# A change to a kernel

A Trainium2 kernel in raw Bass. Each change is traced through the code before it is run; then its result is given, and at the end why.

## The inputs

From the reference program:

~~~python
kernel_name = 'mk_adaln_d1_jaxref_r4_2f674a'
~~~

The reference program's inputs, by name, type and shape:

~~~text
L0_attn_inputs_q: float32 [4, 2048, 256]
L0_attn_Wq: float32 [256, 256]
L0_attn_bq: float32 [256]
L0_attn_Wk: float32 [256, 256]
L0_attn_bk: float32 [256]
L0_attn_Wv: float32 [256, 256]
L0_attn_bv: float32 [256]
L0_attn_Wo: float32 [256, 256]
L0_attn_bo: float32 [256]
L0_ffn_wqkv: float32 [2, 256, 1536]
L0_ffn_q_scale: float32 [2, 64]
L0_ffn_k_scale: float32 [2, 64]
L0_ffn_wo: float32 [2, 512, 256]
L0_ffn_ln_g: float32 [2, 256]
L0_ffn_ln_b: float32 [2, 256]
L0_ffn_w1: float32 [2, 256, 1364]
L0_ffn_b1: float32 [2, 1364]
L0_ffn_w2: float32 [2, 682, 256]
L0_ffn_b2: float32 [2, 256]
L0_c: float32 [4, 256]
L0_wmod: float32 [256, 1536]
~~~

## The kernel

This version passes the check below. Parts that the changes do not touch are left out, as marked.

~~~python
from contextlib import ExitStack, contextmanager
import concourse.bass as bass
from concourse import mybir
ALU = mybir.AluOpType
ACT = mybir.ActivationFunctionType
AXX = mybir.AxisListType.X
F32 = mybir.dt.float32
F32R = mybir.dt.float32r
BF16 = mybir.dt.bfloat16
P = 128
B, S, D = 4, 2048, 256
DC = D // P
G = 512
TPG = G // P
# ... lines 15 to 18 left out
H, DH = 8, 64
INNER = H * DH
PAIRS = H // 2
# ... lines 22 to 35 left out
def cleared_semaphores(nc):
    taken = []
    def take(name):
        taken.append(nc.alloc_semaphore(name=name))
        return taken[-1]
    yield take
    nc.clear_and_free_semaphores(taken)
    nc.all_engine_barrier()
def setup_program(nc, ctx, dram, keep):
    with ExitStack() as own:
# ... lines 46 to 105 left out
        def _(dve):
# ... lines 107 to 112 left out
            nc.vector.tensor_copy(c_rep[:, :, :, :], c_act[:, :, :].unsqueeze(3).to_broadcast([P, DC, B, P])).then_inc(rep_done, 1)
# ... lines 114 to 121 left out
            for v, sg in ((keep["garow"][:, :, :], row_sign[:, :, :]), (modv[:, 5 * DC:6 * DC, :], sign[:, :, :])):
                chained(nc.vector.tensor_scalar(sg, v, 0.0, 2.0, ALU.is_ge, ALU.mult))
                chained(nc.vector.tensor_scalar(sg, sg, -1.0, None, ALU.add))
                chained(nc.vector.tensor_tensor(v, v, sg, ALU.mult))
                chained(nc.vector.tensor_scalar(v, v, 0.25, None, ALU.max))
                chained(nc.vector.tensor_tensor(v, v, sg, ALU.mult))
            for g in range(NG):
                chained(nc.vector.tensor_copy(keep["gbg"][:, g, :], modv[:, 5 * DC:6 * DC, g // GPB]))
def linear_attention_program(nc, dram, keep):
    WPB = GPB * TPG
    HPC = P // AD
    with ExitStack() as own:
# ... lines 134 to 201 left out
        def _(sp):
# ... lines 203 to 207 left out
            def body(b, first, second, more):
                for g in range(GPB):
# ... lines 210 to 214 left out
                    if first and more:
# ... lines 216 to 220 left out
                if second:
                    store_h0(b - 1, GPB - 1)
                    if first and more:
# ... lines 224 to 230 left out
            row = lambda src: dram[src].rearrange("(a n) -> a n", a=1).to_broadcast([P, D])
# ... lines 232 to 242 left out
        def _(pool):
# ... lines 244 to 247 left out
            nc.gpsimd.tensor_tensor(gabo[:, :, :], garow[:, :, :], bo[:, :].unsqueeze(1).to_broadcast([P, B, D]), ALU.mult).then_inc(s["gabo_set"], 1)
            for b in range(B):
                nc.gpsimd.tensor_tensor(wog[:, b, :, :], wo[:, :, :], garow[:, b, :].unsqueeze(1).to_broadcast([P, DC, D]), ALU.mult).then_inc(s["wog_set"], 1)
            pool.wait_ge(s["gabo_set"], 1)
            def body(b, first, second, more):
                if not first:
                    return
                for g in range(GPB):
# ... lines 256 to 261 left out
                    nc.gpsimd.tensor_tensor(xr[:, g, :, :], xt[:, g, :, :], gabo[:, bass.ds(b, 1), :].to_broadcast([P, TPG, D]), ALU.add).then_inc(s["xr_done"], 1)
            bodies(pool, body)
        @block.scalar
        def _(act):
# ... lines 266 to 279 left out
            def body(b, first, second, more):
                if first:
                    act.wait_ge(s["mod1_set"], b + 1)
                    modulate(b * WPB, 0)
                for w in range(WPB):
# ... lines 285 to 291 left out
                    if first:
# ... lines 293 to 324 left out
        def _(pe):
# ... lines 326 to 345 left out
            def body(b, first, second, more):
                if first:
# ... lines 348 to 351 left out
                for w in range(WPB):
                    m, m2 = b * WPB + w, (b - 1) * WPB + w
                    if first:
# ... lines 355 to 365 left out
                    if first:
# ... lines 367 to 383 left out
                    if first:
# ... lines 385 to 401 left out
        def _(dve):
            def statistics(b, g, t):
# ... lines 404 to 408 left out
                nc.vector.tensor_scalar(idle[:, :], idle[:, :], 1.0, None, ALU.mult)
                nc.vector.bn_aggr(mv[:, g % 2, t, :], stats[:, t, :]).then_inc(s["mv_done"], 1)
            def normalise(b, g, t):
# ... lines 412 to 414 left out
                nc.vector.tensor_scalar(xn[:, g % 2, t, :], xt[:, g % GPB, t, :], mv[:, g % 2, t, 0:1], rstd[:, g % 2, t:t + 1],
                                        ALU.subtract, ALU.mult).then_inc(s["xn_done"], 1)
            def normalise2(b, w):
# ... lines 418 to 420 left out
                nc.vector.tensor_scalar(hn[:, g % 2, t, :], xr[:, g, t, :], mv2[:, g % 2, t, 0:1], rstd2[:, g % 2, t:t + 1],
                                        ALU.subtract, ALU.mult).then_inc(s["hn_done"], 1)
            def divide(m, w):
# ... lines 424 to 428 left out
                nc.vector.tensor_tensor(o[:, w % 2, :].rearrange("p (c h d) -> p c h d", c=DC, d=AD), nd[:, :, 0:P].rearrange("p c (h d) -> p c h d", d=AD),
                                        den[:, :, :].unsqueeze(3).to_broadcast([P, DC, HPC, AD]), ALU.mult).then_inc(s["o_done"], 1)
            def body(b, first, second, more):
                if first:
                    if not isinstance(b, int) or b > 0:
                        dve.wait_ge(s["hT_done"], b * WPB)
                    nc.vector.tensor_scalar(mod1[:, :], modv[:, :, bass.ds(b, 1)].rearrange("p m a -> p (m a)"), 1.0, None, ALU.mult).then_inc(s["mod1_set"], 1)
                if second:
                    dve.wait_ge(s["h0_done"], (b - 1) * WPB + SEED)
                    nc.vector.tensor_scalar(mod2[:, :], modv[:, :, bass.ds(b - 1, 1)].rearrange("p m a -> p (m a)"), 1.0, None, ALU.mult).then_inc(s["mod2_set"], 1)
                    divide((b - 1) * WPB, 0)
                for w in range(WPB):
                    g, t = w // TPG, w % TPG
                    m, m2 = b * WPB + w, (b - 1) * WPB + w
                    if first:
# ... lines 444 to 449 left out
                    if first:
# ... lines 451 to 457 left out
                    if first:
# ... lines 459 to 468 left out
                    if second:
# ... lines 470 to 476 left out
                        nc.vector.tensor_scalar(idle[:, :], idle[:, :], 1.0, None, ALU.mult)
# ... lines 478 to 481 left out
                if first:
                    dve.wait_ge(s["acc_done"], (b + 1) * WPB)
                    nc.vector.tensor_copy(ksum[:, :], acc[:, :, P]).then_inc(s["ks_set"], 1)
                    nc.vector.tensor_tensor(kvd[:, :, 0:P], acc[:, :, 0:P], blocks[:, :].unsqueeze(1).to_broadcast([P, DC, P]), ALU.mult).then_inc(s["kvd_done"], 1)
                    dve.wait_ge(s["ks_set"], b + 1)
                    for c in range(DC):
                        nc.vector.tensor_scalar(kvd[:, c, P:], blocks[:, 0:P:AD], ksum[:, c:c + 1], None, ALU.mult).then_inc(s["kvd_done"], 1)
# ... lines 489 to 496 left out
def layer_weights(nc, ctx):
    sb = lambda name, shape, dt=F32: ctx.enter_context(nc.sbuf_tensor(name, shape, dt))
    return {
# ... lines 500 to 504 left out
        "qks": sb("qks", [P, 4, DH]),
    }
def weights_program(nc, layer, dram, keep, weights):
    with ExitStack() as own:
# ... lines 509 to 526 left out
        def _(sp):
            sp.dma_start(col[:, :], dram["cols"][layer]).then_inc(small_in, 16)
            sp.dma_start(weights["qks"][:, :, :], dram["qks"][layer:layer + 1].to_broadcast([P, 4, DH])).then_inc(small_in, 16)
# ... lines 530 to 550 left out
        def _(pool):
# ... lines 552 to 558 left out
            for c in range(DC):
                nc.gpsimd.tensor_scalar(w1s[:, c], w1[:, c], col[:, LG + c:LG + c + 1], None, ALU.mult).then_inc(scaled, 1)
# ... lines 561 to 580 left out
def layer_program(nc, layer, dram, keep, weights):
# ... lines 582 to 584 left out
    UNITS = TPG * ST
    PROJ = 3 * UNITS
    PASSES = ((0, 0), (0, 1), (1, 0))
    with ExitStack() as own:
# ... lines 589 to 595 left out
        tab = sb("tab", [P, TPG, 4, DH])
# ... lines 597 to 604 left out
        qk = sb("qk", [P, 2, 2, H, DH])
        sq = sb("sq", [P, 2 * INNER])
        ss = sb("ss", [P, 2, 2 * H])
        lss = sb("lss", [P, 2 * H])
        rg = sb("rg", [P, 2 * H])
        nt = sb("nt", [P, 2 * H])
        rr = sb("rr", [P, 2, 2 * H])
        q8 = sb("q8", [P, 2, H])
        rot = sb("rot", [P, 2, 2, H, DH])
        qz = sb("qz", [P, 2, H, P])
# ... lines 615 to 633 left out
        names = ("tab_in zeroed bands tab_set xh_set xl_set proj_done qkv_set sq_done sums_done ss_done ln_done rr_done newton "
                 "rn_done q8_done rot_done sum_done kn_done turn_done turn_set s_done mx_done nb_done exp_done rcp_done pn_done "
# ... lines 636 to 647 left out
        def _(sp):
            def load_x(i, st):
                sp.dma_start(xin[:, st, :, 1:], source[bass.ds(i + st * STEPS, 1)].rearrange("a p (c n) -> (a p) c n", c=DC)).then_inc(x_in[st], 16)
            def load_tab(i):
                sp.dma_start(tab[:, :, :, :], dram["tab"][:, bass.ds((i % GPB) * TPG, TPG), :, :]).then_inc(s["tab_in"], 16)
            def step(i, more):
                if more:
                    sp.wait_ge(s["rot_done"], (i + 1) * UNITS * 2)
                    load_tab(i + 1)
                    sp.wait_ge(x_halo[0], i + 1)
                    load_x(i + 1, 0)
                if last_layer:
                    sp.wait_ge(s["pt_done"], (i + 1) * UNITS * 2)
                    for st in range(ST):
                        sp.dma_start(x1[:, st, :, :], x1_rows[bass.ds(i + st * STEPS, 1)].rearrange("a (t p) d -> p (a t) d", p=P)).then_inc(x1_in[st], 16)
                if more:
                    sp.wait_ge(x_halo[1], i + 1)
                    load_x(i + 1, 1)
            sp.wait_ge(s["zeroed"], ZEROED)
            load_x(0, 0)
            load_tab(0)
            load_x(0, 1)
            with sp.Fori(0, STEPS - 1) as i:
                step(i, True)
            step(STEPS - 1, False)
        @block.gpsimd
        def _(pool):
            z = s["zeroed"]
            nc.gpsimd.memset(xin[:, :, :, 0:1], 0.0).then_inc(z, 1)
            nc.gpsimd.memset(qz[:, :, :, :], 0.0).then_inc(z, 1)
            nc.gpsimd.memset(x2[:, :, :, 0:1], 0.0).then_inc(z, 1)
            nc.gpsimd.memset(kT[:, :, :, TPG - 1, :], 0.0).then_inc(z, 1)
            nc.gpsimd.memset(v[:, :, TPG - 1, :], 0.0).then_inc(z, 1)
            nc.gpsimd.memset(band[:, :, :], 0.0).then_inc(z, 1)
            nc.gpsimd.memset(band0[:, 1:, :, :], 0.0).then_inc(z, 1)
            nc.gpsimd.memset(band0[:, 0, 0, :], 0.0).then_inc(z, 1)
            nc.gpsimd.memset(band0[:, 0, 1, :], BLOCKED).then_inc(z, 1)
            for n, seeded in enumerate(SEEDED):
                nc.gpsimd.memset(seed[:, n:n + 1], 0.0).then_inc(seeded, SEED)
            pool.wait_ge(z, ZEROED)
            for view, pattern, cm in ((band[:, 0, :], [[1, P]], -1), (band[:, 1, :], [[-1, P]], 1),
                                      (band0[:, :, 0, :], [[0, GPB], [-1, P]], 1),
                                      (band0[:, 1:, 1, :], [[0, GPB - 1], [1, P]], -1)):
                nc.gpsimd.affine_select(out=view, in_=view, compare_op=ALU.is_ge, fill=BLOCKED, base=0,
                                        pattern=pattern, channel_multiplier=cm).then_inc(s["bands"], 1)
            def scale_tab(i):
                pool.wait_ge(s["tab_in"], i * 16 + 16)
                nc.gpsimd.tensor_tensor(tab[:, :, :, :], tab[:, :, :, :], qks[:, :, :].unsqueeze(1).to_broadcast([P, TPG, 4, DH]), ALU.mult).then_inc(s["tab_set"], 1)
            def low_x(i, k):
                u, r, st, w = i * UNITS + k, k % 2, k % ST, k // ST
                pool.wait_ge(s["xh_set"], (u + 1) * DC)
# ... lines 699 to 712 stand in the diff
            def norm_p(i, k, h):
                u = i * UNITS + k
                pool.wait_ge(s["rcp_done"], u * 2 + h + 1)
                w = pr[:, h, :, :]
                nc.gpsimd.tensor_tensor(w, w, ri[:, h, :].unsqueeze(2).to_broadcast([P, 4, 2 * P]), ALU.mult).then_inc(s["pn_done"], 1)
            def ahead(i):
# ... lines 719 to 736 stand in the diff
                norm_p(i, UNITS - 1, 1)
                if more:
                    ahead(i + 1)
            ahead(0)
            with pool.Fori(0, STEPS - 1) as i:
                step(i, True)
            step(STEPS - 1, False)
        @block.scalar
        def _(act):
            def high_x(i, k):
                u, r, st, w = i * UNITS + k, k % 2, k % ST, k // ST
                if w == 0:
                    act.wait_ge(x_in[st], i * 16 + 16)
                for c in range(DC):
                    o = 1 + w * P - c
                    nc.scalar.activation(xw[:, r, 0, c, :], xin[:, st, c, o:o + P], ACT.Copy).then_inc(s["xh_set"], 1)
            def take(i, k, j):
                u, r, st, w = i * UNITS + k, k % 2, k % ST, k // ST
                act.wait_ge(s["proj_done"], u * 3 + j + 1)
                dst = qk[:, r, j, :, :].rearrange("p h d -> p (h d)") if j < 2 else v[:, st, w, :]
                nc.scalar.activation(dst, pj[:, (3 * k + j) % 2, :], ACT.Copy).then_inc(s["qkv_set"], 1)
            def squares(i, k, first=False):
                u, r = i * UNITS + k, k % 2
                act.wait_ge(s["qkv_set"], u * 3 + 2)
                if not first:
                    act.wait_ge(s["sums_done"], u)
                nc.scalar.activation(sq[:, :], qk[:, r].rearrange("p j h d -> p (j h d)"), ACT.Square).then_inc(s["sq_done"], 1)
            def inverse_norms(i, k):
                u, r = i * UNITS + k, k % 2
                act.wait_ge(s["ss_done"], u + 1)
                nc.scalar.activation(lss[:, :], ss[:, r, :], ACT.Ln, scale=float(2 ** 20)).then_inc(s["ln_done"], 1)
                act.wait_ge(s["ln_done"], u + 1)
                nc.scalar.activation(rg[:, :], lss[:, :], ACT.Exp, scale=-0.5, bias=keep["ln2x10"][:, 0:1]).then_inc(s["rr_done"], 1)
            def softmax(i, k, h):
                u, r = i * UNITS + k, k % 2
                if k >= 1:
                    act.wait_ge(s["pt_done"], u * 2 + h - 1)
                for d in range(4):
                    if d % 2 == 0:
                        act.wait_ge(s["nb_done"], (u * 2 + h) * 2 + d // 2 + 1)
                    e = nc.scalar.activation(pr[:, h, d, :], sc[:, d // 2, (d % 2) * 2 * P:(d % 2 + 1) * 2 * P], ACT.Exp,
                                             scale=q8[:, r, 4 * h + d:4 * h + d + 1], bias=nb[:, h, d:d + 1],
                                             accum_out=rs[:, h, d:d + 1])
                    if d % 2 == 1:
                        e.then_inc(s["exp_done"], 1)
            def take_pt(i, k, h):
                u = i * UNITS + k
                act.wait_ge(s["pt_done"], u * 2 + h + 1)
                if last_layer and k == 0:
                    act.wait_ge(stored[h], i * 16 + SEED)
                nc.scalar.activation(prT[:, h, 0:4, :].rearrange("p a q -> p (a q)"), pt[:, 0, :], ACT.Copy).then_inc(s["ptA"], 1)
            def inverse_deviation(i, st):
                n = i * ST + st
                act.wait_ge(s["var_done"], n + 1)
                if st > 0:
                    act.wait_ge(s["hn_done"], n)
                nc.scalar.activation(rsw[:, :], pt[:, 0, :], ACT.Ln, bias=eps[:, 0:1]).then_inc(s["lnw_done"], 1)
                act.wait_ge(s["lnw_done"], n + 1)
                nc.scalar.activation(rsw[:, :], rsw[:, :], ACT.Exp, scale=-0.5).then_inc(s["rsw_done"], 1)
            def square_centred(i, st):
                act.wait_ge(s["xc_done"], i * ST + st + 1)
                nc.scalar.activation(attn[:, st, 2:4, :], attn[:, st, 0:2, :], ACT.Square).then_inc(s["sqm_done"], 1)
            def high_norm(i, st):
                act.wait_ge(s["hn_done"], i * ST + st + 1)
                if st > 0:
                    act.wait_ge(s["ag_done"], (i * ST + st) * HC)
                for c in range(DC):
                    nc.scalar.activation(hn[:, 0, c, :], attn[:, st, c, :], ACT.Copy).then_inc(s["nh_done"], 1)
            def gelu(i, st, c):
                m = (i * ST + st) * HC + c
                act.wait_ge(s["ag_done"], m + 1)
                if st > 0 or c >= 2:
                    act.wait_ge(s["hl_done"], m - 1)
                if c < FULL:
                    out, gate, bias = act_g[:, c % 2, :], HIDDEN_BANKS[c % 3][1], col[:, B1 + FULL + c:B1 + FULL + c + 1]
                else:
                    tail = slice(GATE, GATE + TAIL)
                    out, gate, bias = act_g[0:TAIL, c % 2, :], HIDDEN_BANKS[c % 3][0][tail, :], col[tail, B1 + 2 * FULL:B1 + NUP]
                nc.scalar.activation(out, gate, ACT.Gelu, bias=bias).then_inc(s["gelu_done"], 1)
            def high_hidden(i, st, c):
                m = (i * ST + st) * HC + c
                act.wait_ge(s["prod_done"], m + 1)
                if st > 0 or c >= 2:
                    act.wait_ge(s["w2_done"], m - 1)
                n = P if c < FULL else TAIL
                nc.scalar.activation(hid[0:n, c % 2, 0, :], act_g[0:n, c % 2, :], ACT.Copy).then_inc(s["hh_done"], 1)
            def step(i, more):
                for k in range(UNITS):
                    if k + 2 < UNITS:
                        act.wait_ge(s["proj_done"], (i * UNITS + k + 1) * 3)
                        high_x(i, k + 2)
                    if k > 0:
# ... lines 829 to 836 stand in the diff
                    if k + 2 < UNITS:
                        for j in range(2):
                            act.wait_ge(s["rot_done"], (i * UNITS + k + 1) * 2)
                            take(i, k + 2, j)
                        squares(i, k + 2)
                take_pt(i, UNITS - 1, 0)
                take_pt(i, UNITS - 1, 1)
                square_centred(i, 0)
                if more:
                    high_x(i + 1, 0)
                inverse_deviation(i, 0)
                high_norm(i, 0)
                if more:
                    act.wait_ge(s["rot_done"], (i + 1) * UNITS * 2)
                    take(i + 1, 0, 0)
                    take(i + 1, 0, 1)
                    squares(i + 1, 0)
                square_centred(i, 1)
                if more:
                    take(i + 1, 0, 2)
                    high_x(i + 1, 1)
                inverse_deviation(i, 1)
                if more:
                    inverse_norms(i + 1, 0)
                for st in range(ST):
                    for c in range(HC):
                        if c > 0:
                            high_hidden(i, st, c - 1)
                        gelu(i, st, c)
                        if st == 0 and c == HC - 1:
                            high_norm(i, 1)
                        if st == 0 and c == 2 and more:
                            take(i + 1, 1, 0)
                            take(i + 1, 1, 1)
                            squares(i + 1, 1)
                    high_hidden(i, st, HC - 1)
                    if st == 1 and more:
                        nc.scalar.preload_act_table_set("natural_log_exp_and_others")
                    if not last_layer:
                        act.wait_ge(s["y_used"], i * ST + st + 1 + SEED)
                        act.dma_start(dram["mid"][bass.ds(i + st * STEPS, 1)].rearrange("a p (c n) -> (a p) c n", c=DC), x2[:, st, :, 1:]).then_inc(stored[st], 16)
                if last_layer:
                    for st in range(ST):
                        n = i * ST + st
                        act.wait_ge(s["rows_set"], n + 1)
                        act.dma_start(dram["out"][bass.ds(i + st * STEPS, 1)].rearrange("a (t p) d -> p (a t) d", p=P), rows[:, st, :, :]).then_inc(stored[st], 16)
            nc.scalar.preload_act_table_set("natural_log_exp_and_others")
            act.wait_ge(s["zeroed"], ZEROED)
            high_x(0, 0)
            take(0, 0, 0)
            take(0, 0, 1)
            squares(0, 0, first=True)
            take(0, 0, 2)
            high_x(0, 1)
            take(0, 1, 0)
            take(0, 1, 1)
            inverse_norms(0, 0)
            squares(0, 1)
            with act.Fori(0, STEPS - 1) as i:
                step(i, True)
            step(STEPS - 1, False)
            for st in range(ST):
                act.wait_ge(stored[st], STEPS * 16 + SEED)
        @block.tensor
        def _(pe):
            def project(i, k, js, bank_free=True):
                u, r = i * UNITS + k, k % 2
                pe.wait_ge(s["xl_set"], (u + 1) * DC)
                for j in js:
                    if bank_free:
                        pe.wait_ge(s["qkv_set"], u * 3 + j - 1)
                    n = 0
                    for c in range(DC):
                        for a, b in PASSES:
                            mm = nc.tensor.matmul(pj[:, (3 * k + j) % 2, :], xw[:, r, a, c, :], wqkv[:, b, c, j * INNER:(j + 1) * INNER],
                                                  start=(n == 0), stop=(n == DC * 3 - 1))
                            n += 1
# ... lines 914 to 920 stand in the diff
            def turn_k(i, k):
                u = i * UNITS + k
                pe.wait_ge(s["kn_done"], u + 1)
                pe.wait_ge(s["turn_set"], u * 3 + 2)
                turn(1)
            def turn(j):
                for c in range(PAIRS):
                    mm = nc.tensor.transpose(tp[:, c * P:(c + 1) * P], rot[:, 0, j, 2 * c:2 * c + 2, :].rearrange("p h d -> p (h d)"), ident[:, :])
                mm.then_inc(s["turn_done"], 1)
            def scores(i, k, h):
                u, r, st, w = i * UNITS + k, k % 2, k % ST, k // ST
                if h == 0:
                    pe.wait_ge(s["turn_set"], u * 3 + 3)
                for b in range(2):
                    if k > 0 or h > 0:
                        pe.wait_ge(s["exp_done"], (u * 2 + h) * 2 + b - 1)
                    if w > 0:
                        mask = band[:, :, :].unsqueeze(1).to_broadcast([P, 2, 2, P])
                    else:
                        mask = band0[:, bass.ds(i % GPB, 1), :, :].to_broadcast([P, 2, 2, P])
                    nc.tensor.matmul(sc[:, b, :].rearrange("p (a b q) -> p a b q", a=2, b=2), identb[:, :], mask, start=True, stop=False)
                    for d in range(2):
                        hd = 4 * h + 2 * b + d
                        keys = kT[:, st, hd // 2, w - 1:w + 1, :] if w > 0 else kT[:, st, hd // 2, 0:TPG:TPG - 1, :]
                        mm = nc.tensor.matmul(sc[:, b, d * 2 * P:(d + 1) * 2 * P], qz[:, r, hd, :], keys, start=False, stop=(d == 1))
                    mm.then_inc(s["s_done"], 1)
            def turn_p(i, k, h):
                u = i * UNITS + k
                pe.wait_ge(s["pn_done"], u * 2 + h + 1)
                if k > 0 or h > 0:
                    pe.wait_ge(s["ptA"], u * 2 + h)
                    pe.wait_ge(s["ptB"], u * 2 + h)
                for a in range(8):
                    mm = nc.tensor.transpose(pt[:, a // 4, (a % 4) * P:(a % 4 + 1) * P], pr[:, h, a // 2, (a % 2) * P:(a % 2 + 1) * P], ident[:, :])
                mm.then_inc(s["pt_done"], 1)
            def values(i, k, h):
                u, st, w = i * UNITS + k, k % ST, k // ST
                pe.wait_ge(s["ptA"], u * 2 + h + 1)
                pe.wait_ge(s["ptB"], u * 2 + h + 1)
                if h == 0:
                    if k > 0:
                        pe.wait_ge(s["o_set"], u)
                    pe.wait_ge(s["qkv_set"], u * 3 + 3)
                slots = (w - 1, w) if w > 0 else (0, TPG - 1)
                for c in range(2):
                    pair = 2 * h + c
                    for blk in range(2):
                        for e in range(2):
                            mm = nc.tensor.matmul(ov[e * DH:(e + 1) * DH, pair * P:(pair + 1) * P],
                                                  v[:, st, slots[blk], (2 * pair + e) * DH:(2 * pair + e + 1) * DH],
# ... lines 971 to 1010 left out
            def step(i, more):
                for k in range(UNITS):
# ... lines 1013 to 1024 left out
                    if k == UNITS - 1:
                        pe.wait_ge(s["o_set"], (i + 1) * UNITS - 1)
                        pe.wait_ge(s["qkv_set"], (i + 1) * PROJ)
# ... lines 1028 to 1053 left out
                up(i, 0, 1)
                pe.wait_ge(s["rsw_done"], i * ST + 2)
                up(i, 0, 2)
                if more:
                    project(i + 1, 1, (0, 1))
                    pe.wait_ge(s["qkv_set"], (i + 1) * PROJ + 5)
                down(i, 0, 0)
                for c in range(3, HC):
                    up(i, 0, c)
                    down(i, 0, c - 2)
                down(i, 0, HC - 2)
                for c in range(HC):
                    if c == 0:
                        pe.wait_ge(s["nl_done"], (i + 1) * ST * DC)
                    up(i, 1, c)
                    if c == 0:
                        down(i, 0, HC - 1)
                    if c == 2:
                        pe.wait_ge(s["y_used"], i * ST + 1 + SEED)
                    if c >= 2 and c < HC - 1:
                        down(i, 1, c - 2)
                if more:
                    pe.wait_ge(s["prod_done"], (i + 1) * ST * HC - 2)
                    turn_q(i + 1, 0)
                down(i, 1, HC - 3)
                down(i, 1, HC - 2)
                if more:
                    turn_k(i + 1, 0)
                if last_layer:
                    pe.wait_ge(s["prod_done"], (i + 1) * ST * HC - 1)
                    finish(i, 0)
                down(i, 1, HC - 1)
                if last_layer:
                    finish(i, 1)
                    pe.wait_ge(s["rows_set"], i * ST + 1)
            pe.wait_ge(s["zeroed"], ZEROED)
            pe.wait_ge(s["bands"], 4)
            project(0, 0, (0, 1), bank_free=False)
            project(0, 0, (2,))
            project(0, 1, (0, 1))
            turn_q(0, 0, first=True)
            turn_k(0, 0)
            with pe.Fori(0, STEPS - 1) as i:
                step(i, True)
# ... lines 1098 to 1116 stand in the diff
                dve.wait_ge(s["sq_done"], u + 1)
                nc.vector.tensor_reduce(ss[:, r, :], sq[:, :].rearrange("p (h d) -> p h d", d=DH), AXX, ALU.add).then_inc(s["sums_done"], 1)
                dve.wait_ge(s["sums_done"], u + 1)
                nc.vector.tensor_scalar(ss[:, r, :], ss[:, r, :], 1e-24, None, ALU.max).then_inc(s["ss_done"], 1)
            def scale_q(i, k):
                u, r = i * UNITS + k, k % 2
                dve.wait_ge(s["rr_done"], u + 1)
                nc.vector.tensor_tensor(nt[:, :], rg[:, :], rg[:, :], ALU.mult).then_inc(s["newton"], 1)
                dve.wait_ge(s["newton"], u * 2 + 1)
                nc.vector.scalar_tensor_tensor(out=nt[:, :], in0=nt[:, :], scalar=-0.5, in1=ss[:, r, :], op0=ALU.mult, op1=ALU.mult).then_inc(s["newton"], 1)
                dve.wait_ge(s["newton"], u * 2 + 2)
                nc.vector.scalar_tensor_tensor(out=rr[:, r, :], in0=nt[:, :], scalar=1.5, in1=rg[:, :], op0=ALU.add, op1=ALU.mult).then_inc(s["rn_done"], 1)
                dve.wait_ge(s["rn_done"], u + 1)
                nc.vector.tensor_scalar(q8[:, r, :], rr[:, r, 0:H], QK_SCALE, None, ALU.mult).then_inc(s["q8_done"], 1)
            def take_q(i, k):
                u, r = i * UNITS + k, k % 2
                dve.wait_ge(s["turn_done"], u * 2 + 1)
                for e in range(2):
                    half = slice(e * DH, (e + 1) * DH)
                    nc.vector.tensor_copy(qz[half, r, e::2, :], tp[half, :].rearrange("p (a q) -> p a q", q=P)).then_inc(s["turn_set"], 1)
            def take_k(i, k):
                u, st, w = i * UNITS + k, k % ST, k // ST
                dve.wait_ge(s["turn_done"], u * 2 + 2)
                nc.vector.tensor_copy(kT[:, st, :, w, :], tp[:, :].rearrange("p (a q) -> p a q", q=P)).then_inc(s["turn_set"], 1)
            def maxima(i, k, h):
                u, r = i * UNITS + k, k % 2
                dve.wait_ge(s["q8_done"], u + 1)
                for b in range(2):
                    n = (u * 2 + h) * 2 + b + 1
                    heads = slice(2 * b, 2 * b + 2)
                    dve.wait_ge(s["s_done"], n)
                    nc.vector.tensor_reduce(mx[:, heads], sc[:, b, :].rearrange("p (d j) -> p d j", j=2 * P), AXX, ALU.max).then_inc(s["mx_done"], 1)
                    dve.wait_ge(s["mx_done"], n)
                    nc.vector.scalar_tensor_tensor(out=nb[:, h, heads], in0=mx[:, heads], scalar=-1.0, in1=q8[:, r, 4 * h + 2 * b:4 * h + 2 * b + 2],
                                                   op0=ALU.mult, op1=ALU.mult).then_inc(s["nb_done"], 1)
            def inverse_sums(i, k, h):
                u = i * UNITS + k
                dve.wait_ge(s["exp_done"], (u * 2 + h + 1) * 2)
                nc.vector.reciprocal(ri[:, h, :], rs[:, h, :]).then_inc(s["rcp_done"], 1)
            def take_pt(i, k, h):
                u = i * UNITS + k
                dve.wait_ge(s["pt_done"], u * 2 + h + 1)
                if last_layer and k == 0:
                    dve.wait_ge(stored[h], i * 16 + SEED)
                nc.vector.tensor_copy(prT[:, h, 4:8, :].rearrange("p a q -> p (a q)"), pt[:, 1, :]).then_inc(s["ptB"], 1)
            def take_o(i, k):
                u, st, w = i * UNITS + k, k % ST, k // ST
                dve.wait_ge(s["pv_done"], u * 2 + 2)
                nc.vector.tensor_copy(attn[:, st, :, w * P:(w + 1) * P], ov[:, :].rearrange("p (a q) -> p a q", q=P)).then_inc(s["o_set"], 1)
            def residual(i, st):
# ... lines 1167 to 1173 left out
                nc.vector.tensor_scalar(xin[:, st, 1, 0:1], xin[:, st, 1, G:G + 1], flags[:, bass.ds((i + 1) % GPB, 1)], None, ALU.mult).then_inc(x_halo[st], 1)
            def centre(i, st):
# ... lines 1176 to 1178 left out
                    m = nc.vector.tensor_tensor(attn[:, st, c, :], x2[:, st, c, 1 - c:1 - c + G], (tp[:, :], pt[:, 1, :])[st], ALU.subtract)
                m.then_inc(s["xc_done"], 1)
                dve.wait_ge(s["xc_done"], n + 1)
                nc.vector.tensor_scalar(x2[:, st, 1, 0:1], x2[:, st, 1, G:G + 1], flags[:, bass.ds((i + 1) % GPB, 1)], None, ALU.mult).then_inc(s["x2_halo"], 1)
            def add_squares(i, st):
                n = i * ST + st
                dve.wait_ge(s["sqm_done"], n + 1)
                nc.vector.tensor_tensor(attn[:, st, 2, :], attn[:, st, 2, :], attn[:, st, 3, :], ALU.add).then_inc(s["sqs_done"], 1)
            def normalise(i, st):
                n = i * ST + st
                dve.wait_ge(s["rsw_done"], n + 1)
                nc.vector.tensor_tensor(attn[:, st, 0:2, :], attn[:, st, 0:2, :], rsw[:, :].unsqueeze(1).to_broadcast([P, DC, G]), ALU.mult).then_inc(s["hn_done"], 1)
            def low_norm(i, st):
                n = i * ST + st
                for c in range(DC):
                    dve.wait_ge(s["nh_done"], n * DC + c + 1)
                    nc.vector.tensor_tensor(hn[:, 1, c, :], attn[:, st, c, :], hn[:, 0, c, :].bitcast(F32), ALU.subtract).then_inc(s["nl_done"], 1)
            def hidden(i, st, c):
                dve.wait_ge(s["gelu_done"], (i * ST + st) * HC + c + 1)
                n, at = (P, B1 + c) if c < FULL else (TAIL, B1 + 2 * FULL)
                nc.vector.scalar_tensor_tensor(out=act_g[0:n, c % 2, :], in0=HIDDEN_BANKS[c % 3][0][0:n, :], scalar=col[0:n, at:at + 1],
                                               in1=act_g[0:n, c % 2, :], op0=ALU.add, op1=ALU.mult).then_inc(s["prod_done"], 1)
            def low_hidden(i, st, c):
                dve.wait_ge(s["hh_done"], (i * ST + st) * HC + c + 1)
                n = P if c < FULL else TAIL
                nc.vector.tensor_tensor(hid[0:n, c % 2, 1, :], act_g[0:n, c % 2, :], hid[0:n, c % 2, 0, :].bitcast(F32), ALU.subtract).then_inc(s["hl_done"], 1)
            def output(i, st):
                n = i * ST + st
                dve.wait_ge(s["w2_done"], (n + 1) * HC)
                dve.wait_ge(s["x2_halo"], n + 1)
                for c in range(DC):
                    m = nc.vector.scalar_tensor_tensor(out=x2[:, st, c, 1:], in0=pj[:, c, :], scalar=col[:, B2 + c:B2 + c + 1],
                                                       in1=x2[:, st, c, 1:], op0=ALU.add, op1=ALU.add)
                m.then_inc(s["y_used"], 1)
                if last_layer:
                    dve.wait_ge(s["y_used"], n + 1 + SEED)
                    for c in range(DC):
                        m = nc.vector.tensor_scalar(x2[:, st, c, 1:], x2[:, st, c, 1:], gbg[:, bass.ds(i + st * STEPS, 1), c], None, ALU.mult)
                    m.then_inc(s["x3_done"], 1)
            def add_x1(i, st):
                n = i * ST + st
                dve.wait_ge(s["fin_done"], n + 1)
                dve.wait_ge(x1_in[st], i * 16 + 16)
                nc.vector.tensor_tensor(rows[:, st, :, :], (sc, pt)[st][:, :, :].rearrange("p j n -> p (j n)").rearrange("p (t d) -> p t d", d=D), x1[:, st, :, :], ALU.add).then_inc(s["rows_set"], 1)
# ... lines 1223 to 1242 stand in the diff
                residual(i, 0)
                take_pt(i, UNITS - 1, 1)
                take_o(i, UNITS - 1)
                centre(i, 0)
                add_squares(i, 0)
                normalise(i, 0)
                residual(i, 1)
                low_norm(i, 0)
                centre(i, 1)
                if more:
                    sums(i + 1, 0)
                add_squares(i, 1)
                normalise(i, 1)
                if more:
                    scale_q(i + 1, 0)
                for st in range(ST):
                    for c in range(HC):
                        if c > 0:
                            low_hidden(i, st, c - 1)
                        hidden(i, st, c)
# ... lines 1263 to 1290 stand in the diff
PHASE_A = ("c", "wmod", "acol", "Wq", "Wk", "Wv", "Wo", "bk", "bv", "bo", "x")
def persistent(nc, ctx):
    sb = lambda name, shape, dt=F32: ctx.enter_context(nc.sbuf_tensor(name, shape, dt))
    return {
        "gbg": sb("gbg", [P, NG, DC]),
        "ident": sb("ident", [P, P]),
        "identb": sb("identb", [P, P], BF16),
        "flags": sb("flags", [P, GPB]),
        "eps": sb("eps", [P, 1]),
        "mean_w": sb("mean_w", [P, P]),
        "ln2x10": sb("ln2x10", [P, 1]),
    }
def first_block(nc, ctx):
    sb = lambda name, shape, dt=F32: ctx.enter_context(nc.sbuf_tensor(name, shape, dt))
    return {
        "modv": sb("modv", [P, MODS * DC, B]),
        "garow": sb("garow", [P, B, D]),
        "acol": sb("acol", [P, DC]),
        "blocks": sb("blocks", [P, P]),
    }
def layout(inputs):
    import numpy as np
    a = {k.replace("L0_attn_", "").replace("L0_", ""): np.ascontiguousarray(v) for k, v in inputs.items()}
    cols = lambda v: v.reshape(-1, P).T
    out = {n: a[n] for n in ("Wq", "Wk", "Wv", "Wo", "bk", "bv", "bo", "wmod")}
    out["x"] = a["inputs_q"]
    out["c"] = np.ascontiguousarray(a["c"].reshape(B, DC, P).transpose(2, 1, 0))
    out["acol"] = np.ascontiguousarray(cols(a["bq"]))
    L = {k.replace("L0_ffn_", ""): np.ascontiguousarray(v) for k, v in inputs.items() if k.startswith("L0_ffn_")}
    for n in ("wqkv", "w1", "w2"):
        out[n] = L[n]
    out["wo"] = L["wo"]
    depth = L["w2"].shape[0]
    half = lambda v: np.concatenate([v[:, DH // 2:], v[:, :DH // 2]], axis=1)
    out["qks"] = np.ascontiguousarray(np.stack([L["q_scale"], L["k_scale"], half(L["q_scale"]), half(L["k_scale"])], axis=1))
    gap = np.zeros(GATE - TAIL, np.float32)
    def up_bias(b):
        value, gate = b[:HID], b[HID:]
        return cols(np.concatenate([value[:FULL * P], gate[:FULL * P], value[FULL * P:], gap, gate[FULL * P:], gap]))
    out["cols"] = np.ascontiguousarray(np.stack([np.concatenate(
        [cols(L["ln_g"][l]), cols(L["ln_b"][l]), up_bias(L["b1"][l]), cols(L["b2"][l])], axis=1) for l in range(depth)]))
    out["tab"] = rotation_table()
    return out
def rotation_table():
    import numpy as np
    f = np.float32
    half_idx = np.arange(0, DH, 2, dtype=f)
    inv_freq = (f(1.0) / f(10000.0) ** (half_idx / f(DH))).astype(f)
    t = np.arange(S, dtype=f)
    freqs = t[:, None] * inv_freq[None, :]
    base = (half_idx + f(0.4 * DH)) / f(1.4 * DH)
# ... lines 1342 to 1346 left out
    return np.ascontiguousarray(t4.reshape(S // P, P, 4, DH).transpose(1, 0, 2, 3).astype(f))
def build_program(nc, arrays, out):
# ... lines 1349 to 1353 left out
    with ExitStack() as ctx:
        keep = persistent(nc, ctx)
        with ExitStack() as first:
            known = {**keep, **first_block(nc, first)}
# ... lines 1358 to 1375 left out
~~~

## The check

Each version is built for the chip and then run in the instruction-level simulator with its race detector on. The run must end, and the outputs must be finite and agree with the reference within bounds. A version can fail by a data race, a semaphore race, a deadlock, NaN or inf, wrong values, a read of memory that it has not written, or a refusal by the build. The simulator fills memory that was never written with NaN and refuses most reads of bytes that still belong to an earlier tile. The race detector takes semaphore waits and drains, with what follows from them, as order. Queue order serves between TensorE's matmuls and transposes, except in the row-tile case below; on another engine it does not order a compute instruction's write after an earlier compute instruction's read, whatever the distance. It also counts as data races, when nothing orders them, two engines on one PSUM bank and 32-partition quadrant, reads included; two matmuls from different row tiles of one tiling mode into one bank and quadrant; and two Pool instructions in which different Q7 cores both read or both write the same 16 partitions, the cores being counted from each operand's start partition. A wait on an engine's compute instruction covers its earlier compute instructions. Most reads of SBUF or PSUM bytes last written under another tensor's name are refused, padding included.

## Change 1, to the kernel above

~~~diff
--- before.py
+++ after.py
@@ -699,14 +699,14 @@
                 for c in range(DC):
                     o = 1 + w * P - c
                     nc.gpsimd.tensor_tensor(xw[:, r, 1, c, :], xin[:, st, c, o:o + P], xw[:, r, 0, c, :].bitcast(F32), ALU.subtract).then_inc(s["xl_set"], 1)
-            def rotate(i, k):
+            def rotate(i, k, j):
                 u = i * UNITS + k
-                pool.wait_ge(s["rot_done"], u * 2 + 2)
-                a, b = rot[:, 0, :, :, :], rot[:, 1, :, :, :]
+                pool.wait_ge(s["rot_done"], u * 2 + j + 1)
+                a, b = rot[:, 0, j, :, :], rot[:, 1, j, :, :]
                 nc.gpsimd.tensor_tensor(a, a, b, ALU.add).then_inc(s["sum_done"], 1)
             def norm_k(i, k):
                 u, r = i * UNITS + k, k % 2
-                pool.wait_ge(s["sum_done"], u + 1)
+                pool.wait_ge(s["sum_done"], u * 2 + 2)
                 pool.wait_ge(s["rn_done"], u + 1)
                 kk = rot[:, 0, 1, :, :]
                 nc.gpsimd.tensor_tensor(kk, kk, rr[:, r, H:].unsqueeze(2).to_broadcast([P, H, DH]), ALU.mult).then_inc(s["kn_done"], 1)
@@ -719,18 +719,19 @@
                 low_x(i, 0)
                 scale_tab(i)
                 low_x(i, 1)
-                rotate(i, 0)
+                rotate(i, 0, 0)
+                rotate(i, 0, 1)
                 norm_k(i, 0)
             def step(i, more):
                 for k in range(UNITS):
                     if k > 0:
                         norm_p(i, k - 1, 1)
-                    if k == 0:
-                        rotate(i, 1)
+                    if k + 1 < UNITS:
+                        rotate(i, k + 1, 0)
                     if k + 2 < UNITS:
                         low_x(i, k + 2)
-                    if 0 < k < UNITS - 1:
-                        rotate(i, k + 1)
+                    if k + 1 < UNITS:
+                        rotate(i, k + 1, 1)
                     norm_p(i, k, 0)
                     if k + 1 < UNITS:
                         norm_k(i, k + 1)
@@ -829,8 +830,8 @@
                         take_pt(i, k - 1, 1)
                     softmax(i, k, 0)
                     if k + 1 < UNITS:
+                        take(i, k + 1, 2)
                         inverse_norms(i, k + 1)
-                        take(i, k + 1, 2)
                     if k + 1 < UNITS:
                         take_pt(i, k, 0)
                     softmax(i, k, 1)
@@ -914,7 +915,7 @@
                     mm.then_inc(s["proj_done"], 1)
             def turn_q(i, k, first=False):
                 u = i * UNITS + k
-                pe.wait_ge(s["sum_done"], u + 1)
+                pe.wait_ge(s["sum_done"], u * 2 + 1)
                 if not first:
                     pe.wait_ge(s["turn_set"], u * 3)
                 turn(0)
@@ -1098,19 +1099,18 @@
             step(STEPS - 1, False)
         @block.vector
         def _(dve):
-            def rotate(i, k, first=False):
+            def rotate(i, k, j, first=False):
                 u, r, w = i * UNITS + k, k % 2, k // ST
-                if k == 0:
+                if k == 0 and j == 0:
                     dve.wait_ge(s["tab_set"], i + 1)
-                dve.wait_ge(s["qkv_set"], u * 3 + 2)
+                dve.wait_ge(s["qkv_set"], u * 3 + j + 1)
                 if not first:
-                    dve.wait_ge(s["turn_done"], u * 2)
-                t = tab[:, w, :, :]
-                nc.vector.tensor_tensor(rot[:, 0, :, :, :], qk[:, r], t[:, 0:2, :].unsqueeze(2).to_broadcast([P, 2, H, DH]), ALU.mult).then_inc(s["rot_done"], 1)
+                    dve.wait_ge(s["turn_done"], u * 2 + j - 1)
+                nc.vector.tensor_tensor(rot[:, 0, j, :, :], qk[:, r, j], tab[:, w, j, :].unsqueeze(1).to_broadcast([P, H, DH]), ALU.mult)
                 hw = DH // 2
                 for e in range(2):
-                    m = nc.vector.tensor_tensor(rot[:, 1, :, :, e * hw:(e + 1) * hw], qk[:, r, :, :, (1 - e) * hw:(2 - e) * hw],
-                                                t[:, 2:4, e * hw:(e + 1) * hw].unsqueeze(2).to_broadcast([P, 2, H, hw]), ALU.mult)
+                    m = nc.vector.tensor_tensor(rot[:, 1, j, :, e * hw:(e + 1) * hw], qk[:, r, j, :, (1 - e) * hw:(2 - e) * hw],
+                                                tab[:, w, 2 + j, e * hw:(e + 1) * hw].unsqueeze(1).to_broadcast([P, H, hw]), ALU.mult)
                 m.then_inc(s["rot_done"], 1)
             def sums(i, k):
                 u, r = i * UNITS + k, k % 2
@@ -1223,20 +1223,23 @@
             def step(i, more):
                 for k in range(UNITS):
                     if 0 < k < UNITS - 1:
-                        rotate(i, k + 1)
+                        rotate(i, k + 1, 0)
                     maxima(i, k, 0)
                     if k > 0:
                         take_pt(i, k - 1, 1)
+                    if 0 < k < UNITS - 1:
+                        rotate(i, k + 1, 1)
+                    inverse_sums(i, k, 0)
                     if k + 1 < UNITS:
                         sums(i, k + 1)
-                    inverse_sums(i, k, 0)
-                    if k + 1 < UNITS:
                         take_q(i, k + 1)
                         scale_q(i, k + 1)
-                    if k > 0:
+                    else:
                         take_o(i, k - 1)
                     maxima(i, k, 1)
                     take_pt(i, k, 0)
+                    if 0 < k < UNITS - 1:
+                        take_o(i, k - 1)
                     inverse_sums(i, k, 1)
                     if k + 1 < UNITS:
                         take_k(i, k + 1)
@@ -1263,28 +1266,33 @@
                         if st == 0 and c == HC - 1:
                             low_norm(i, 1)
                         if st == 0 and c == 4 and more:
-                            rotate(i + 1, 0)
+                            rotate(i + 1, 0, 0)
+                            rotate(i + 1, 0, 1)
                         if st == 1 and c == HC - 1 and more:
                             take_q(i + 1, 0)
                     low_hidden(i, st, HC - 1)
                     if st == 1 and more:
                         take_k(i + 1, 0)
                     if st == 1 and not last_layer and more:
-                        rotate(i + 1, 1)
+                        rotate(i + 1, 1, 0)
+                        rotate(i + 1, 1, 1)
                     if st == 1 and last_layer:
                         add_x1(i, 0)
                     output(i, st)
                 if last_layer:
                     if more:
-                        rotate(i + 1, 1)
+                        rotate(i + 1, 1, 0)
+                        rotate(i + 1, 1, 1)
                     add_x1(i, 1)
             dve.wait_ge(s["zeroed"], ZEROED)
-            rotate(0, 0, first=True)
+            rotate(0, 0, 0, first=True)
+            rotate(0, 0, 1, first=True)
             sums(0, 0)
             scale_q(0, 0)
             take_q(0, 0)
             take_k(0, 0)
-            rotate(0, 1)
+            rotate(0, 1, 0)
+            rotate(0, 1, 1)
             with dve.Fori(0, STEPS - 1) as i:
                 step(i, True)
             step(STEPS - 1, False)
~~~

### Trace

1. The hunks in order.
 - Pool `rotate(i, k, j)`: works on `rot[:, 0, j]` and `rot[:, 1, j]`, waits `rot_done >= 2u+j+1`, and increments `sum_done` twice per unit. `norm_k` waits `sum_done >= 2u+2`.
 - Pool `ahead` and `step`: both halves are called; `rotate(i, k+1, 0)` precedes `low_x(i, k+2)` and `rotate(i, k+1, 1)` follows it.
 - ACT: `take(i, k+1, 2)` (reads `pj`, writes `v`) moves ahead of `inverse_norms(i, k+1)`.
 - PE: `turn_q` waits `sum_done >= 2u+1`.
 - DVE `rotate`: split by `j`; waits `qkv_set >= 3u+j+1` and `turn_done >= 2u+j-1`; its first product loses its increment.
 - DVE `step`: the second half follows `take_pt(k-1, 1)`, `inverse_sums(k, 0)` precedes `sums(k+1)`, and `take_o(k-1)` moves for k = 1..6.
 - DVE tail and prologue: each call becomes two calls.

2. Counts of `rot_done`. Formerly there were two increments per unit, one after each product group. Now `m.then_inc(s["rot_done"], 1)` runs once per j, again two per unit. The SP wait `(i + 1) * UNITS * 2` and the ACT waits `(i * UNITS + k + 1) * 2` therefore still mean a whole unit. With `UNITS = TPG * ST` and units alternating over two streams, the first step ends at 16. The first product has no increment, but a wait on a DVE instruction covers the earlier ones, so Pool's `2u+j+1` covers `rot[:, 0, j]` as well as the halves of `rot[:, 1, j]`.

3. Counts of `sum_done`. Unit u gives 2u+1 after j=0 and 2u+2 after j=1, provided Pool runs the halves in unit order. `ahead` runs (0,0), (0,1). Step k=0 runs (1,0), (1,1); k=3 runs (4,0), (4,1); k=6 runs (7,0), (7,1); k=7 runs none. The order holds. The printed waiters are `turn_q` (2u+1, needing only half 0) and `norm_k` (2u+2, needing half 1), both rewritten. No printed waiter keeps the old scale.

4. Could DVE overwrite `rot` while PE or Pool still reads it? Before half 0 of unit u it waits `turn_done >= 2u-1`. Turns run q then k per unit, so 2(u-1)+1 = 2u-1 is `turn_q` of unit u-1, the reader of `rot[:, 0, 0]`. That turn waited for Pool's sum, which read `rot[:, 1, 0]`. Half 1 waits 2u, which is `turn_k` of u-1; that waited `kn_done`, and `norm_k` waited for the second sum. For u=1 the values are 1 and 2; for u=8 they are 15 and 16. With `first=True` nothing was read before. Closed.

5. `turn_q` may now read `rot[:, 0, 0]` while Pool adds into `rot[:, 0, 1]`. The slices are disjoint in the free dimension. `norm_k` reads what Pool itself wrote, and the Trainium skill's GPSIMD Engine Reference says consecutive Pool instructions are no barrier between cores; the wait `sum_done >= 2u+2` stands between. All these operands start at partition 0, so each core keeps its own partitions.

6. Shapes. `rot[:, 0, j]` and `qk[:, r, j]` are [P, H, DH]; `tab[:, w, j, :].unsqueeze(1)` broadcasts to [P, H, DH]. The halves are [P, H, 32] against `tab[:, w, 2 + j, ...]`. `qks` is stacked q, k, half q, half k, so 2+j is the swapped table of the same operand. The values match the former `t[:, 0:2]` and `t[:, 2:4]`. All are SBUF tensors on VectorE with equal start partitions.

7. Input side of DVE `rotate`. `qkv_set >= 3u+1` is safe only if ACT takes in order j=0,1,2 per unit. ACT runs (0,0),(0,1),(0,2),(1,0),(1,1), then in step k=0 (1,2),(2,0),(2,1), and at k=6 (7,2). Next come (i+1,0,0..2), (i+1,1,0..1). The order holds. Reuse of `qk[:, r]` still waits for both halves through `(i*UNITS+k+1)*2`. `squares(k)` also read that slot on ACT; `inverse_norms(k)` waited `ss_done` for it one trip earlier.
 `tab_set` is waited only at k=0, j=0, and j=1 follows on the same engine.

8. ACT swap. `take(k+1, 2)` no longer follows the `ss_done` wait. Does it need it for `v` or `pj`? The data come under `proj_done`. A previous reader of `v` such as slot TPG-1 is `values` of units 0 and 1; by k=5, ACT has waited for `pt_done` of unit 4, and PE's earlier matmuls are covered. The other slots were last read in the previous step, before the waits of its tail. `lss` and `rg`: the next write follows `ss_done` of unit k+1, and DVE issues `sums(k+1)` after `scale_q(k)` has waited `rr_done` and `rn_done`. Closed.

9. Can the swap hang? `inverse_norms(k+1)` now waits behind PE's `project(k+1, (2,))`. The cycle would need PE to place `turn_k(k+1)` ahead of that projection, since `turn_k` needs `kn_done`, then `rn_done`, then `rr_done`. PE's trip order is in lines 1013 to 1024 and 1028 to 1053, left out. What prints: the old ACT order already took j=2 before `take_pt(k, 0)` and `softmax(k, 1)`, so the projection stood ahead of `values(k, 0)` and `turn_p(k, 1)`. Scores and `turn_p(k, 0)` ahead of it would still be harmless, for neither needs unit k+1's norms. No printed line gives the cycle.

10. DVE order, trip k=3. `rotate(4, 0)` needs `take(4, 0)`, which ACT ended trip 2 with. `maxima(3, 0)` needs scores. `take_pt(2, 1)` needs `norm_p(2, 1)`, first on Pool's trip 3. `rotate(4, 1)` then feeds Pool, which waits only at its second half; Pool's `low_x(5)` before it depends on ACT's `high_x(5)`, first on ACT's trip. `inverse_sums(3, 0)` needs `softmax(3, 0)`, which on ACT precedes both swapped calls, so it does not need `sums(4)`. Pool then runs `norm_p(3, 0)`. `sums(4)`, `take_q(4)` (needing only Pool's half 0) and `scale_q(4)` follow. No cycle.

11. Earlier `inverse_sums(k, 0)` overwrites `ri[:, 0]`, read by Pool's `norm_p(k-1, 0)`. DVE passed `take_pt(k-1, 0)` in the previous trip, and its `pt_done` came after `pn_done`. Closed.

12. `take_o(k-1)` now follows `take_pt(k, 0)` for k=1..6. `values(k, 0)` waits `o_set >= u` before writing `ov`, but it first needs `ptB` of (k, 0), which DVE gives before `take_o`. No cycle, and PE cannot write `ov` early. At k=7 the `else` keeps `take_o(6)` before `maxima(7, 1)`, so PE's `wait_ge(s["o_set"], (i + 1) * UNITS - 1)` can reach 7. Trips 1 to 7 plus the tail call give 8.

13. Tail. DVE calls `rotate(i+1, 0, 0..1)` and `rotate(i+1, 1, 0..1)` where the whole calls stood; the second pair follows `take_k(i+1, 0)`, so turns 17 and 18 are already met. Pool's `ahead(i+1)` and its trip k=0 match these.

14. Weighing. Counts, slices, reuse and printed orders all close. The riskiest new access is DVE writing `rot[:, 0, 0]` on the weaker wait, closed by `dve.wait_ge(s["turn_done"], u * 2 + j - 1)` with turns in q, k order. The remainder is a hang through the unseen PE order in step 9. The forecast is a pass.

Verdict before the run: it passes the check (chance of passing: 84 in 100).

### Result

The version passed the check.

## Why change 1 passed

A near version deadlocked:

~~~text
DeadlockException: Deadlock detected!
simulate(): machine quiescent with 9 timeline(s) still parked — deadlock:
  Core 0: DVE waits for PE, PE waits for DVE.
  The program has branches, so an instruction said to be still to come may never run.
  Core 0: DVE is stuck at I-9288 (TensorCopy, kernel.py:1161): l0_pt_done (Sem127) is 14 and must be >= 15. PE I-6418 (Matmult, kernel.py:955) adds 1 on each pass of its loop, and PE is stuck in that loop at I-7228; 31 more instructions would add to it.
[cut]
~~~

From that version to this one:

~~~diff
--- before.py
+++ after.py
@@ -1235,7 +1235,9 @@
                         take_q(i, k + 1)
                         scale_q(i, k + 1)
+                    else:
+                        take_o(i, k - 1)
                     maxima(i, k, 1)
                     take_pt(i, k, 0)
-                    if k > 0:
+                    if 0 < k < UNITS - 1:
                         take_o(i, k - 1)
                     inverse_sums(i, k, 1)
~~~

The place that could most easily have broken is the postponed `take_o(i, k - 1)`. In trips 1 to 6 it may follow `take_pt(i, k, 0)`. At k = 7 it may not, because PE has an extra wait there: `pe.wait_ge(s["o_set"], (i + 1) * UNITS - 1)`, 7 in the first step. Trips 1 to 6 supply only 6; the seventh increment is `take_o(i, 6)`. The `else:` branch issues it before `maxima(i, k, 1)` and `take_pt(i, k, 0)`, and `if 0 < k < UNITS - 1:` stops a second call.

The near version used `if k > 0:` after `take_pt(i, k, 0)` for every trip. Its message has DVE at a TensorCopy needing `l0_pt_done` >= 15 with 14 present. Since `take_pt` waits for `u * 2 + h + 1`, 15 is unit 7, half 0. So DVE held `take_o` of unit 6 behind a transpose that PE had not issued. For PE's wait the message gives only I-7228, and the lines that place the `o_set` wait before `turn_p` are partly left out. The diff still narrows it down: the two versions differ only in where `take_o(i, 6)` stands, and `o_set` is the only count that it raises, so PE was held for that increment, which fits the printed wait for 7. The deciding rule comes from the code: each engine's queue is in order, and the increment that releases PE must not stand behind a DVE wait that PE can meet only after it is released.

The trace in hindsight. The forecast was right. Step 12 decided it: it kept `take_o(6)` before `maxima(7, 1)` and matched that to PE's wait for 7, the edge on which the near version deadlocked. The final weighing named the `turn_done` wait as the riskiest access; that wait closes, but the near run points to `take_o`. Step 9 rested on left-out PE lines, and the pass settles its doubt about a hang through the swapped ACT order in the simulator. What a chip does was not run.

To carry over. When a consumer is postponed past another wait in a software-pipelined loop, check the last trip separately for an extra wait on the partner engine, and make sure the increment it needs is not queued behind a wait that the partner meets only after that extra wait.
